# A change to a kernel

A Trainium2 kernel in Tile. Each change is traced through the code before it is run; then its result is given, and at the end why.

## The inputs

The reference program's inputs, by name, type and shape:

~~~text
x: float32 [4, 32, 128, 128]
L0_conv_norm1_w: float32 [1]
L0_conv_norm1_b: float32 [1]
L0_conv_Kcw: float32 [1, 32, 32, 17, 2]
L0_conv_Ksw: float32 [32, 1]
L0_conv_Qcw: float32 [1, 32, 32, 17, 2]
L0_conv_Qsw: float32 [32, 1]
L0_conv_Vcw: float32 [1, 32, 32, 17, 2]
L0_conv_Vsw: float32 [32, 1]
L0_conv_Pcw: float32 [32, 1, 64, 33, 2]
L0_conv_Psw: float32 [1, 32]
L0_conv_attn_w: float32 [1]
L0_conv_attn_b: float32 [1]
L0_conv_norm2_w: float32 [1]
L0_conv_norm2_b: float32 [1]
L0_conv_m0cw: float32 [1, 1, 64, 33, 2]
L0_conv_m0sw: float32 [1, 1]
L0_conv_m1cw: float32 [1, 1, 64, 33, 2]
L0_conv_m1sw: float32 [1, 1]
L0_conv_mon_w: float32 [1]
L0_conv_mon_b: float32 [1]
L1_attn_W1: float32 [256, 16]
L1_attn_b1: float32 [16]
L1_attn_w2: float32 [16, 1]
L1_attn_b2: float32 [1]
L1_ffn_router_w: float32 [128, 8]
L1_ffn_router_b: float32 [8]
L1_ffn_expert_w: float32 [8, 128, 128]
L1_ffn_expert_b: float32 [8, 128]
~~~

## The kernel

This version passes the check below. Parts that the changes do not touch are left out, as marked.

~~~python
import numpy as np
import concourse.bass as bass
import concourse.tile as tile
from concourse import mybir
from concourse.masks import make_identity
F32 = mybir.dt.float32
AF = mybir.ActivationFunctionType
ALU = mybir.AluOpType
AX = mybir.AxisListType
PSUM = bass.MemoryType.PSUM
P = 128
B, T, H, C = 4, 32, 128, 128
NH = 32
KX, KY = 64, 33
# ... lines 15 to 20 left out
NE = 8
IC = 1024
NB = IC // P
# ... lines 24 to 28 left out
def _constants():
# ... lines 30 to 34 left out
    rows = np.concatenate([c, -s, -c], 1)
# ... lines 36 to 48 left out
    twice_p = np.where(p[:, None] % 64 == 0, 1.0, 2.0)
    half = [(p[:, None] < 64).astype(np.float64), (p[:, None] >= 64).astype(np.float64)]
    rows_of = np.concatenate([twice_p * half[0], twice_p * half[1], *half], 1)
    same = (p[:, None] % 32 == np.arange(32)[None, :]).astype(np.float64)
    block = (p[:, None] // 32 == np.arange(4)[None, :]).astype(np.float64)
    eye = np.eye(32)
    comb = np.zeros((4, 32, 3, 32))
# ... lines 56 to 60 left out
    of_group = p[:, None] // 4 == np.arange(32)[None, :]
    by_p = np.concatenate(
        [rows, inv_rows, cols1, cols2, *mcol, same, block, twice_p, rows_of, comb.reshape(P, 96), halves, group, of_group / 4],
# ... lines 64 to 67 left out
KR = 64 + KY
NCONST = 192 + 128 + 2 * NX + 3 * KR + 32 + 4 + 1 + 4 + 96 + 64 + P + 32
NM = KX * KY
NK = 13
def _signs():
    groups = []
    a = 0
    for m in GROUP_SIZES:
        s = np.zeros((A + 1, 2**m), np.float32)
# ... lines 77 to 79 left out
        groups.append(s)
        a += m
    groups[0][A] = 1.0
    return np.concatenate(groups, 1)
def _inv_std(nc, small, out, var, eps, nhalf):
    n = out.shape[1]
# ... lines 86 to 98 stand in the diff
            eng = nc.sync if g % 16 == 0 else nc.scalar
            eng.dma_start(out=xt[:, g : g + GI], in_=x[b, g : g + GI].rearrange("t w c -> w t c"))
        return xt
    loaded = load(0)
    cst = const.tile([P, NCONST], F32, name="cst")
    nc.sync.dma_start(out=cst, in_=by_p)
    icols = const.tile([KR, 2, P], F32, name="icols")
    nc.sync.dma_start(out=icols, in_=inv_cols)
    icol, icol_m = icols[: 2 * KY, 0], icols[:, 1]
    at = [0]
    def columns(n):
        at[0] += n
        return cst[:, at[0] - n : at[0]]
    rows = columns(192)
    inv = columns(128)
    cols1, cols2 = columns(NX), columns(NX)
    mcol, mcol_re, mcol_im = columns(KR), columns(KR), columns(KR)
    same, block, twice, rows_of = columns(32), columns(4), columns(1), columns(4)
    comb, halves, group, of_group = columns(96), columns(64), columns(P), columns(32)
# ... lines 118 to 124 stand in the diff
    nc.vector.memset(one_of_8, 0.0)
    nc.vector.memset(one_of_8[:, 7:8], 1.0)
    ones = const.tile([P, P], F32, name="ones")
    nc.vector.memset(ones, 1.0)
    mre, mim, cross = [], [], []
    for n in range(2):
        w = const.tile([KR, 2, KX], F32, name=f"mw{n}")
        nc.vector.memset(w, 0.0)
        m = const.tile([KR, 2, KX], F32, name=f"mm{n}", tag="mm")
# ... lines 134 to 136 left out
        for r in (0, 64):
            for k in (slice(1, 32), slice(33, 64)):
# ... lines 139 to 143 left out
        wi = const.tile([KR, 2, KX], F32, name=f"mi{n}")
        nc.vector.tensor_scalar(wi[:, 0], w[:, 1], -1.0, None, ALU.mult)
        nc.vector.tensor_copy(wi[:, 1], w[:, 1])
        mre.append(w[:, 0])
        mim.append(wi)
    cross = const.tile([KR, KX], F32, name="cross")
    nc.vector.tensor_scalar(cross, mre[1], twice[:KR], None, ALU.mult)
    w_re = const.tile([P, KA, NH], F32, name="w_re")
    w_im = const.tile([P, KA, NH], F32, name="w_im")
    qk = const.tile([NH, NH], F32, name="qk")
    gb = const.tile([P, 2, 2, NM], F32, name="gb")
    hs = const.tile([NH, 4], F32, name="hs")
    nc.scalar.dma_start(out=hs, in_=heads)
    ks, qs, vs, psw = (hs[:, i : i + 1] for i in range(4))
    pv = const.tile([2 * NH, 1], F32, name="pv")
    nc.scalar.dma_start(out=pv[:NH], in_=heads[:, 2:3])
    nc.scalar.dma_start(out=pv[NH:], in_=heads[:, 2:3])
    psw2 = const.tile([2 * NH, 1], F32, name="psw2")
    nc.scalar.dma_start(out=psw2[:NH], in_=heads[:, 3:4])
    nc.scalar.dma_start(out=psw2[NH:], in_=heads[:, 3:4])
    nc.vector.tensor_mul(pv, pv, psw2)
    work = [
        tc.tile_pool(name="l0_grp", bufs=2),
# ... lines 167 to 181 stand in the diff
        out = per_image(name)
        if isinstance(b, float) or b.shape[1] == 1:
            nc.vector.tensor_scalar(out, a, b, None, op)
# ... lines 185 to 187 left out
    def inv_std(name, var, n=T):
        ve, r, t = (one(f"{name}{k}", n) for k in ("_ve", "", "_t"))
        nc.vector.tensor_scalar(ve, var, 1e-5, None, ALU.add)
        nc.scalar.activation(r, ve, AF.Ln)
        nc.scalar.activation(r, r, AF.Exp, scale=-0.5)
# ... lines 193 to 197 left out
    def stats(name, st):
        pk = small.tile([P, 2, T], F32, name="pk", tag="pk")
        sq = small.tile([P, T, 2], F32, name="pk_sq", tag="pk_sq")
        nc.vector.tensor_tensor(pk[:, 0], st[:, :, 1], st[:, :, 4], ALU.add)
        nc.vector.tensor_tensor(pk[:, 1], st[:, :, 2], st[:, :, 5], ALU.add)
        nc.vector.tensor_mul(sq, st[:, :, 1::3], st[:, :, 1::3])
# ... lines 204 to 207 left out
        m = ps.tile([P, 2, T], F32, name="m", tag="wide")
# ... lines 209 to 214 left out
    def forward(images, c1, c2, take, change=None):
        n = c1.shape[1]
        z = grp.tile([P, GI, 192], F32, name="z", tag="z")
# ... lines 218 to 224 left out
        for k in range(0, GI, 4):
            px = ps.tile([P, 4, n], F32, name="px", tag="b")
# ... lines 227 to 230 left out
    def forward_rows(images, take):
        z = grp.tile([P, GI, 2, KX], F32, name="zr", tag="z")
        for k in range(0, GI, 4):
            pz = ps.tile([P, 4, P], F32, name="pz4", tag="a")
            for j in range(4):
                nc.tensor.matmul(pz[:, j], images[k + j], rows[:, :P], start=True, stop=True)
            evacuate(z[:, k : k + 4].rearrange("p t r x -> p t (r x)"), pz)
            px = ps.tile([KR, 4, 2, KX], F32, name="px4", tag="b")
            four = slice(k, k + 4)
# ... lines 240 to 243 left out
    def inverse_rows(spec, take):
        for k in range(0, GI, 4):
            pv2 = ps.tile([P, 4, P], F32, name="pv4", tag="a")
            for j in range(4):
                nc.tensor.matmul(pv2[:, j], spec[:, k + j], icol_m, start=True, stop=True)
            v = grp.tile([P, 4, P], F32, name="vr", tag="v", bufs=3)
            evacuate(v, pv2)
            four = ps.tile([P, 4, C], F32, name="four4", tag="b")
            nc.tensor.matmul(four, inv, v, start=True, stop=True)
            take(k, four)
    def inverse(spec, take):
        for k in range(0, GI, 4):
            pv2 = ps.tile([2 * KY, 4, P], F32, name="pv2", tag="a")
            for j in range(4):
                nc.tensor.matmul(pv2[:, j], spec[:, k + j], inv, start=True, stop=True)
            v = grp.tile([2 * KY, 4, P], F32, name="v", tag="v", bufs=3)
            evacuate(v, pv2)
            four = ps.tile([P, 4, C], F32, name="four", tag="b")
# ... lines 262 to 270 stand in the diff
        nc.tensor.matmul(m, matrix, src, start=True, stop=True)
        return m
    def one(name, n=1):
        return small.tile([P, n], F32, name=name, tag=name)
    def image_sums(b, xt):
        rows8 = ps.tile([64, 4, C], F32, name="rows8", tag="wide")
        for g in GROUPS:
            xx2 = grp.tile([P, GI, C], F32, name="xx2", tag="pr", bufs=6)
            nc.scalar.activation(xx2, xt[:, g : g + GI], AF.Square)
            for h in range(2):
                m = g // 4 + h
                for k, src in enumerate((xt[:, 4 * m : 4 * m + 4], xx2[:, 4 * h : 4 * h + 4])):
# ... lines 283 to 289 left out
        ev = grp.tile([64, 4, C], F32, name="ev", tag="v", bufs=3)
        nc.scalar.copy(ev, rows8)
        s12 = ps.tile([P, 2, 512], F32, name="s12", tag="wide")[:, :, :T]
        for j in range(4):
            for k in range(2):
                r = slice(32 * k, 32 * k + 8)
                nc.tensor.matmul(s12[:, k, j::4], ev[r, j], ident[r, r], start=True, stop=True)
        sv = small.tile([P, 2, T], F32, name="sv", tag="pk_sq")
# ... lines 298 to 306 left out
        gr, _ = inv_std("gn_r", gv, 1)
        gs = one("gs")
        nc.vector.tensor_mul(gs, gm, gr)
        both = small.tile([P, 2, 32], F32, name="both", tag="both")
        nc.vector.tensor_scalar(both[:, 0], of_group, gr, None, ALU.mult)
        nc.vector.tensor_scalar(both[:, 1], of_group, gs, -1.0, ALU.mult, ALU.mult)
        by_group = small.tile([P, 2, 32], F32, name="by_group", tag="by_group")
        nc.vector.tensor_copy(by_group, sums("bg", ones, both))
        n = 1 + 2 * KY
        colg = small.tile([P, 2, n], F32, name="colg", tag="colg")
# ... lines 317 to 328 left out
        y12 = small.tile([P, 2, T], F32, name="y12", tag="pk")
# ... lines 330 to 339 left out
        nc.vector.tensor_tensor(yv, my[:, 1], yv, ALU.subtract)
        yr, _ = inv_std("n1_r", yv)
        ysc = scalars(ALU.mult, "n1_s", yr, par[:, N1W : N1W + 1])
# ... lines 343 to 349 stand in the diff
        out = []
        for ri in range(2):
            t = prep.tile([NH, KX, KA], F32, name=f"{name}_{ri}", tag=f"{tag}_{ri}")
            nc.gpsimd.memset(t, 0.0)
            nc.vector.tensor_copy(t[:, 0:16, :], raw[:, 0:16, :, ri])
            nc.vector.tensor_copy(t[:, 48:64, :], raw[:, 16:32, :, ri])
            c0 = prep.tile([NH, KX], F32, name=f"{name}_c0_{ri}", tag=f"c0_{ri}")
            nc.vector.tensor_copy(c0, t[:, :, 0])
            op = ALU.add if ri == 0 else ALU.subtract
            nc.vector.tensor_tensor(t[:, 1:, 0], c0[:, 1:], c0[:, :0:-1], op)
            nc.vector.tensor_scalar(t[:, 1:, 0], t[:, 1:, 0], 0.5, None, ALU.mult)
            if ri == 1:
                nc.vector.memset(t[:, 0:1, 0], 0.0)
            out.append(t)
# ... lines 364 to 368 left out
    t1 = prep.tile([NH, KX, KA], F32, name="t1")
    t2 = prep.tile([NH, KX, KA], F32, name="t2")
    wd = prep.tile([NH, KA, 2, KX], F32, name="wd", tag="wd")
    for part, (a, b, c, d, op) in enumerate(
# ... lines 373 to 376 left out
    ):
# ... lines 378 to 384 left out
        dst = (w_re, w_im)[part]
# ... lines 386 to 405 left out
    def spectra_of_images(b, xt, normed):
        _, colg, m128, ysc = normed
# ... lines 408 to 424 left out
        for part in range(2):
# ... lines 426 to 435 left out
    def value_weights():
# ... lines 437 to 442 left out
        for ri, (b, d, op) in enumerate(
            ((v_re, v_im, ALU.subtract), (v_im, v_re, ALU.add))
        ):
            g = prep.tile([NH, KX, KY], F32, name=f"g{ri}", tag="wd")
            nc.scalar.activation(g, pw[:, :, :, ri], AF.Copy, scale=vs)
# ... lines 448 to 451 left out
            nc.sync.dma_start(out=gd[ri], in_=g.rearrange("n x y -> n (x y)"))
            for k in range(2):
                nc.sync.dma_start(
                    out=gb[:, k, ri],
                    in_=gd[ri, 16 * k : 16 * k + 16].unsqueeze(0).to_broadcast([8, 16, NM]),
                )
    def attention_weights(b, front):
        xx, xm, _ = front
        xs = per_image("xs")
        nc.vector.tensor_copy(xs, xx[:, :, 0])
        xp = ps.tile([P, KA, T], F32, name="xp", tag="wide")
        for y0, n in ((0, 16), (16, 1)):
            nc.scalar.copy(xp[:, y0 : y0 + n], xm[:, y0 : y0 + n])
        tt = [P, T, T]
        so = ps.tile([T, T], F32, name="so", tag="wide")
        xh = per_image("xh")
        nc.vector.tensor_scalar(xh, xs, 0.5, None, ALU.mult)
        for yy in range(KA, 32):
            nc.tensor.matmul(so, xx[:, :, 1 + KY + yy], xx[:, :, 1 + KY + yy], start=yy == KA, stop=False)
        nc.tensor.matmul(so, xh, xs, start=False, stop=True)
        sod = grp.tile([T, T, T], F32, name="sod", tag="pr", bufs=6)
        nc.vector.tensor_tensor(
            sod,
            ident[:T, :T].unsqueeze(2).to_broadcast([T, T, T]),
            so.unsqueeze(1).to_broadcast([T, T, T]),
            ALU.mult,
        )
        sp = ps.tile([P, T, 16], F32, name="sp", tag="b")
        for yy in range(KA):
            xs_p = xp[:, yy].unsqueeze(2).to_broadcast(tt)
            xs_s = xm[:, yy].unsqueeze(2).to_broadcast(tt)
            pa = grp.tile(tt, F32, name="pa", tag="pr", bufs=6)
# ... lines 484 to 493 stand in the diff
                nc.tensor.matmul(
                    sp[32 * j : 32 * j + 32],
                    wt[:, yy],
                    pp[:, :, 16 * h : 16 * h + 16],
                    start=yy == 0,
                    stop=yy == KA - 1,
                )
        spt = grp.tile([P, T, 16], F32, name="spt", tag="v", bufs=3)
        nc.scalar.copy(spt, sp)
        nn = [2 * NH, T, 16]
        sc = ps.tile(nn, F32, name="sc", tag="wide")
# ... lines 505 to 519 left out
        ph = grp.tile(nn, F32, name="ph", tag="pr", bufs=6)
        mx = small.tile([2 * NH, 16], F32, name="mx", tag="mx")
        nc.vector.tensor_reduce(mx, sc.rearrange("n s t -> n t s"), AX.X, ALU.max)
        nc.vector.tensor_tensor(ph, sc, mx.unsqueeze(1).to_broadcast(nn), ALU.subtract)
        nc.scalar.activation(ph, ph, AF.Exp)
        sm = small.tile([2 * NH, 16], F32, name="sm", tag="mx")
        nc.vector.tensor_reduce(sm, ph.rearrange("n s t -> n t s"), AX.X, ALU.add)
        nc.vector.reciprocal(sm, sm)
        nc.vector.tensor_tensor(ph, ph, sm.unsqueeze(1).to_broadcast(nn), ALU.mult)
        prd = dram.tile([2, T, 16, T], F32, name=f"prd_{b}")
        pr = big.tile([P, 4, 2, T], F32, name=f"pr_{b}", tag="prob")
# ... lines 531 to 539 left out
            eng.dma_start(
                out=pr[:, :, k], in_=prd[k].rearrange("(i s) n t -> (s n) i t", i=4)
            )
# ... lines 543 to 554 stand in the diff
        if b + 1 < B:
            loaded = load(b + 1)
        ph, pr = weights
        cp = per_image("cp")
        sel = scalars(ALU.mult, "sel", same, ysc)
        for h in range(2):
            r = slice(32 * h, 32 * h + 32)
            cm = ps.tile([P, T, 16], F32, name="cm", tag="a")
            nc.tensor.matmul(cm, pv[r].to_broadcast([NH, P]), ph[r], start=True, stop=True)
            cd = grp.tile([P, T, 16], F32, name="cd", tag="v", bufs=3)
            nc.vector.tensor_tensor(cd, cm, sel.unsqueeze(2).to_broadcast([P, T, 16]), ALU.mult)
# ... lines 566 to 568 left out
        nc.vector.tensor_add(cp, cp, same)
        bd = small.tile([P, 4, T], F32, name="bd", tag="bd")
        nc.vector.tensor_tensor(
            bd,
            block.unsqueeze(2).to_broadcast([P, 4, T]),
            cp.unsqueeze(1).to_broadcast([P, 4, T]),
            ALU.mult,
        )
        q = big.tile([P, T, C], F32, name=f"q_{b}", tag="q")
        def skips(c0):
            px = ps.tile([P, 4, P], F32, name="pxt", tag="a")
            for k in range(4):
                for j in range(4):
                    nc.tensor.matmul(
                        px[32 * j : 32 * j + 32, k],
                        xt[:, :, c0 + 4 * k + j],
                        ident,
# ... lines 586 to 588 left out
            xq = grp.tile([P, 4, P], F32, name="xq", tag="v", bufs=3)
            for k in range(4):
                g = c0 // 4 + k
                nc.scalar.activation(
# ... lines 593 to 596 left out
                    scale=by_group[:, 0, g : g + 1],
                )
            sk = ps.tile([P, 16, T], F32, name="sk", tag="b")
# ... lines 600 to 603 left out
            nc.scalar.copy(q[:, :, c0 : c0 + 16], sk.rearrange("w c t -> w t c"))
        both = big.tile([P, 2, NM], F32, name=f"rs_{b}", tag="spec")
        rs = both[:, 0].rearrange("p (x y) -> p x y", y=KY)
        at_c = 0
        for x0 in range(0, KX, NK):
            nk = min(NK, KX - x0)
            m = nk * KY
            po = ps.tile([P, NK * KY], F32, name="po", tag="a")[:, :m]
            for i in range(4):
                xb = late.tile([P, 2, NK * KY], F32, name="xb", tag="xb")[:, :, :m]
                for r in range(2):
                    nc.sync.dma_start(
                        out=xb[:, r],
                        in_=xd[8 * i : 8 * i + 8, r, x0 : x0 + nk]
                        .rearrange("s x y -> s (x y)")
                        .unsqueeze(1)
                        .to_broadcast([8, 16, m]),
                    )
                xw = ps.tile([P, 2, 512], F32, name="xw", tag="wide")[:, :, :m]
                for r in range(2):
                    nc.scalar.copy(xw[:, r], xb[:, r])
                for k in range(2):
# ... lines 626 to 635 stand in the diff
                                po[32 * j : 32 * j + 32],
                                pr[:, i, k],
                                u[:, r],
# ... lines 639 to 644 left out
            nc.scalar.copy(rs[:, x0 : x0 + nk].rearrange("p x y -> p (x y)"), po)
        yf = both[:, 1].rearrange("p (t r y) -> p t r y", t=T, r=2)
        for y0 in range(0, KY, 8):
            n = min(8, KY - y0)
            py = ps.tile([P, 8, 2, T], F32, name="py", tag="b")
            for k in range(n):
                for part in range(2):
                    nc.tensor.matmul(
                        py[64 * part : 64 * part + 64, k],
                        rs[:, :, y0 + k],
                        comb[:, 32 * part : 32 * part + 64],
# ... lines 656 to 659 left out
        st = grp.tile([P, T, 6], F32, name="st", tag="st")
        for g in GROUPS:
            def add_p(k, four):
                i = slice(g + k, g + k + 4)
                nc.vector.tensor_tensor(q[:, i], q[:, i], four, ALU.add)
                for t in range(g + k, g + k + 4):
                    nc.vector.bn_stats(st[:, t], q[:, t])
            inverse(yf[:, g : g + GI].rearrange("p t r y -> p t (r y)"), add_p)
        qm, qv = stats("q", st)
        qr, _ = inv_std("q_r", qv)
# ... lines 670 to 672 left out
        r2, _ = inv_std("r2", va)
# ... lines 674 to 681 left out
        def spectra(layer, src):
            spec = big.tile([KR, T, 2, KX], F32, name="spec", tag="spec")
            sq = big.tile([KR, 2, T // 2, 2, KX], F32, name="sqs", tag="yq"[layer])
            shape = [KR, 4, 2, KX]
# ... lines 686 to 691 left out
            for g in GROUPS:
                def weighted(k, px):
                    i = slice(g + k, g + k + 4)
                    part = grp.tile(shape, F32, name="part", tag="part", bufs=2)
# ... lines 696 to 703 left out
        def weighed(name, sq, weights=None):
            s = small.tile([KR, T // 2], F32, name=f"{name}_s", tag=f"{name}_s")
            for k in range(0, T // 2, 8):
                part = sq[:, k : k + 8]
# ... lines 708 to 721 left out
            m = ps.tile([P, T], F32, name="ms", tag="wide")
            for h in range(2):
                k = h + (0 if weights is None else 2)
                by_row = rows_of[:KR, k : k + 1].to_broadcast([KR, P])
# ... lines 726 to 742 left out
        gl = big.tile([P, T, C], F32, name=f"g_{b}", tag="y")
        st = grp.tile([P, T, 6], F32, name="st", tag="st")
        for g in GROUPS:
            def gelu(k, four):
                for j in range(4):
# ... lines 748 to 751 left out
                    nc.scalar.activation(
                        gl[:, t],
                        gl[:, t],
                        AF.Gelu,
                        bias=hb[:, t : t + 1],
                        scale=hs0[:, t : t + 1],
                    )
# ... lines 759 to 771 stand in the diff
        s1 = par[:, S1 : S1 + 1]
        nc.vector.tensor_mul(vc, vc, r1)
        nc.vector.tensor_scalar(vc, vc, s1, 2.0, ALU.mult, ALU.mult)
        nc.vector.tensor_mul(v1, v1, r1)
# ... lines 776 to 779 left out
        rm, _ = inv_std("rm", v1)
# ... lines 781 to 783 left out
        cq = scalars(ALU.mult, "cq", ra, qm)
        cg = scalars(ALU.mult, "cg", c2, glm)
        nc.vector.tensor_tensor(cq, cq, cg, ALU.add)
# ... lines 787 to 793 stand in the diff
                nc.scalar.activation(
                    gl[:, t],
                    gl[:, t],
                    AF.Identity,
                    bias=cq[:, t : t + 1],
                    scale=c2[:, t : t + 1],
                )
            nc.gpsimd.tensor_tensor(xr[:, i], xr[:, i], gl[:, i], ALU.add)
            def last(k, four):
                for j in range(4):
                    t = g + k + j
                    nc.vector.scalar_tensor_tensor(
                        xr[:, t], four[:, j], c3[:, t : t + 1], xr[:, t], ALU.mult, ALU.add
# ... lines 807 to 812 stand in the diff
    nc = tc.nc
    nblk = T
    pools = [
# ... lines 816 to 819 left out
        tc.tile_pool(name="l1_ps", bufs=1, space=PSUM),
    ]
    const, keys, work, small, ps = (p.__enter__() for p in pools)
    tc.keep_in_program_order(nc.scalar.preload_act_table_set("natural_log_exp_and_others"))
    ident = const.tile([P, P], F32, name="ident1")
    make_identity(nc, ident)
    par = const.tile([P, NSMALL], F32, name="par1")
    nc.sync.dma_start(out=par, in_=small_row.partition_broadcast(P))
    nhalf = const.tile([P, 1], F32, name="nhalf1")
    nc.vector.memset(nhalf, -0.5)
    wr = const.tile([P, NE], F32, name="wr")
    nc.sync.dma_start(out=wr, in_=router_w)
    we = const.tile([P, NE, C], F32, name="we")
    nc.scalar.dma_start(out=we, in_=expert_w.rearrange("e d c -> d e c"))
    later = const.tile([P, 2, P], F32, name="later")
    nc.gpsimd.memset(later, 1.0)
    nc.gpsimd.affine_select(
# ... lines 837 to 841 left out
        pattern=[[0, 2], [1, P]],
        channel_multiplier=-1,
    )
    rank = const.tile([P, NE], F32, name="rank")
    for e in range(NE):
        nc.vector.memset(rank[:, e : e + 1], float(NE - e))
    centre = const.tile([P, P + 1], F32, name="centre")
    nc.vector.tensor_scalar(centre[:, :P], ident, 1.0 / C, None, ALU.subtract)
    nc.vector.memset(centre[:, P:], 1.0 / C)
    def misc(name):
        return ps.tile([P, 512], F32, name=name, tag="m")
# ... lines 853 to 897 left out
    def norm_pieces(src, dst, nb, beside=True):
        st = small.tile([P, NB, 6], F32, name="st", tag="ln_st", bufs=3)
        mv = small.tile([P, NB, 2], F32, name="mv", tag="ln_mv", bufs=3)
        r = small.tile([P, NB], F32, name="r", tag="ln_r", bufs=3)
        mr = small.tile([P, NB], F32, name="mr", tag="ln_mr", bufs=3)
        engine = nc.gpsimd if beside else nc.vector
# ... lines 904 to 909 left out
        def scale():
# ... lines 911 to 921 left out
        after = [(NONE, 0.6, 0.0, lambda k=k: aggregate(k)) for k in range(0, nb, 4)]
# ... lines 923 to 956 left out
        sums, after = norm_pieces(xc, own_kx, NB, beside)
# ... lines 958 to 962 left out
    def finish(b, i0, nb, att):
# ... lines 964 to 966 left out
        def stat(tag):
            return small.tile([P, NB], F32, name=tag, tag=tag)[:, :nb]
# ... lines 969 to 986 left out
        hot1, hot2, wgt = (
            small.tile([P, NB, NE], F32, name=n, tag=n)[:, :nb] for n in ("hot1", "hot2", "wgt")
        )
        top1, top2, vm, w1 = (stat(n) for n in ("top1", "top2", "vm", "w1"))
        at = {}
# ... lines 992 to 998 left out
        def first():
# ... lines 1000 to 1035 left out
        sums, after = norm_pieces(xc, x2, nb)
# ... lines 1037 to 1061 left out
    live = {}
    def begin(c, beside=True):
        b, i0 = chunks[c]
        if i0 == 0:
            own = (keys.tile([P, nblk, C], F32, name=f"kx_{b}", tag="kx"),) + tuple(
                keys.tile([P, nblk * P], F32, name=f"{n}_{b}", tag=n) for n in ("ke", "kf")
            )
        else:
            own = state[c - 1][0]
        qs, norm, pieces = prepare(b, i0, own, beside)
        state[c] = (own, qs)
        return norm, pieces
    def operands(u, part):
        c, h, _, _, parts = units[u]
# ... lines 1076 to 1082 left out
    def products(u):
        todo = []
# ... lines 1085 to 1097 left out
        for o, _, _, k, q in sorted(todo, key=lambda t: (t[1] > 0, t[2])):
            nc.tensor.matmul(o, k, q, start=True, stop=True)
    def attend(u):
        c, h, _, is_last, parts = units[u]
# ... lines 1102 to 1125 left out
    norm_1, todo = begin(1, beside=False)
# ... lines 1127 to 1129 left out
    end, ended, ending, keeper = first_unit[1] - 1, [], [], []
    with tc.manual_schedule():
        for u in range(len(units) + 4):
            products(u)
            if u < len(units):
                lo = units[u][2]
# ... lines 1136 to 1139 left out
            if 0 <= u - 1 < len(units):
                v = u - 1
                lo = units[v][2]
# ... lines 1143 to 1149 left out
            if u < len(units):
                lo = units[u][2]
                r = live[u, "r"]
                nc.scalar.activation(r[:, :, lo:], r[:, :, lo:], AF.Exp, scale=-1.0)
            if 0 <= u - 2 < len(units):
                c, h, lo, _, parts = units[u - 2]
                e = live[u - 2, "e"]
                nc.scalar.activation(e[:, lo:], e[:, lo:], AF.Exp)
                if parts[0][0] >= chunks[c][1] + h * QB:
                    own = e[:, lo : lo + len(parts) * P].rearrange("p (k c) -> p k c", c=P)
                    nc.gpsimd.tensor_tensor(own, own, later[:, : len(parts)], ALU.mult)
            if 0 <= u - 4 < len(units):
                attend(u - 4)
                c, h, _, is_last, _ = units[u - 4]
# ... lines 1164 to 1168 left out
            if starts and u >= starts[0][0] and not todo:
                _, c, end = starts.pop(0)
                todo = sum(begin(c), [])
# ... lines 1172 to 1174 left out
            queues = sorted(ended, key=lambda p: len(p) <= 2 * NB)
            queues.insert(0 if hurry else 2, todo)
            pe, dve, pool = False, 0.0, 0.0
            for pieces in queues:
                while pieces:
                    kind, t_dve, t_pool, piece = pieces[0]
# ... lines 1181 to 1265 left out
~~~

## The check

Each version is built for the chip and then run in the instruction-level simulator with its race detector on. The run must end, and the outputs must be finite and agree with the reference within bounds. A version can fail by a data race, a semaphore race, a deadlock, NaN or inf, wrong values, a read of memory that it has not written, or a refusal by the build. The simulator fills memory that was never written with NaN and refuses most reads of bytes that still belong to an earlier tile. Tile gives a tile its slot at its first write; tiles of one tag take their slots in the order in which the code first writes them, while other ready work may be reordered; a deadlock over slots is found when the kernel is built.

## Change 1, to the kernel above

~~~diff
--- before.py
+++ after.py
@@ -86,13 +86,388 @@
     ve = small.tile([P, n], F32, name="ve", tag=f"ve{n}")
     nc.vector.tensor_scalar(ve, var, eps, None, ALU.add)
     nc.gpsimd.tensor_tensor(out, ve, nhalf.to_broadcast([P, n]), ALU.pow)
+def _rearranged(ids, pattern, sizes):
+    def groups(side):
+        out, inside = [], False
+        for tok in side.replace("(", " ( ").replace(")", " ) ").split():
+            if tok in "()":
+                inside = tok == "("
+                if inside:
+                    out.append([])
+            elif inside:
+                out[-1].append(tok)
+            else:
+                out.append([tok])
+        return out
+    left, right = (groups(side) for side in pattern.split("->"))
+    size = dict(sizes)
+    for names, n in zip(left, ids.shape):
+        known = int(np.prod([size[a] for a in names if a in size]))
+        for a in names:
+            if a not in size:
+                size[a] = n // known
+    flat = [a for names in left for a in names]
+    ids = ids.reshape([size[a] for a in flat])
+    ids = ids.transpose([flat.index(a) for names in right for a in names])
+    return ids.reshape([int(np.prod([size[a] for a in names])) for names in right])
+class _View:
+    def __init__(self, tile, part, ids, steps=()):
+        self.tile, self.part, self.ids, self.steps = tile, part, ids, steps
+    @property
+    def shape(self):
+        return [self.part[1] - self.part[0], *self.ids.shape]
+    def _view(self, ids, step, part=None):
+        return _View(self.tile, part or self.part, ids, self.steps + (step,))
+    def __getitem__(self, at):
+        if self.ids is None:
+            return self._view(None, ("__getitem__", (at,), {}))
+        rows, *rest = at if isinstance(at, tuple) else (at,)
+        lo, hi, _ = rows.indices(self.part[1] - self.part[0])
+        part = (self.part[0] + lo, self.part[0] + hi)
+        return self._view(self.ids[tuple(rest)], ("__getitem__", (at,), {}), part)
+    def rearrange(self, pattern, **sizes):
+        ids = self.ids
+        if ids is not None:
+            ids = _rearranged(ids[None], pattern, sizes)[0]
+        return self._view(ids, ("rearrange", (pattern,), sizes))
+    def unsqueeze(self, axis):
+        ids = self.ids if self.ids is None else np.expand_dims(self.ids, axis - 1)
+        return self._view(ids, ("unsqueeze", (axis,), {}))
+    def to_broadcast(self, shape):
+        ids = self.ids if self.ids is None else np.broadcast_to(self.ids, shape[1:])
+        return self._view(ids, ("to_broadcast", (shape,), {}))
+    def get(self):
+        v = self.tile.get()
+        for name, args, kw in self.steps:
+            v = getattr(v, name)(*args, **kw)
+        return v
+    def places(self):
+        if self.ids is None:
+            return np.zeros(1, int)
+        ids = self.ids[tuple(slice(None) if s else slice(0, 1) for s in self.ids.strides)]
+        return np.unique(ids // 512) if self.tile.space == "psum" else ids.ravel()
+    def rows(self):
+        return (0, P) if self.ids is None or self.tile.space == "psum" else self.part
+class _Tile:
+    def __init__(self, ring, space, n, make):
+        self.ring, self.space, self.make, self.real = ring, space, make, None
+        self.uses, self.readers, self.writer = [], [], np.full((4, n), -1)
+    def get(self):
+        if self.real is None:
+            self.real = self.make()
+        return self.real
+class _Ring:
+    def __init__(self, n):
+        self.n, self.free, self.held, self.queues = n, [0.0] * n, {}, {}
+    def allows(self, tile, first):
+        stage = tile.stage
+        if not self.free or self.queues[stage][0] is not tile:
+            return False
+        if stage == first or stage == min(s for s, q in self.queues.items() if q):
+            return True
+        others = sum(n for s, n in self.held.items() if s != first)
+        return others < (self.n if self.n < 3 else self.n // 2 + 1) - (self.n < 3)
+POOLS=[]
+class _Pool:
+    def __init__(self, pool, space, bufs):
+        self.pool, self.space, self.bufs, self.rings = pool, space, bufs, {}; POOLS.append(self)
+    def tile(self, shape, dtype, name, tag=None, bufs=None):
+        ring = self.rings.setdefault(tag or name, _Ring(bufs or self.bufs))
+        kw = {k: v for k, v in (("tag", tag), ("bufs", bufs)) if v is not None}
+        def make():
+            return self.pool.tile(shape, dtype, name=name, **kw)
+        if self.space == "dram":
+            return _View(_Tile(ring, "dram", 1, make), (0, P), None)
+        ids = np.arange(int(np.prod(shape[1:]))).reshape(shape[1:])
+        n = -(-ids.size // 512) if self.space == "psum" else ids.size
+        return _View(_Tile(ring, self.space, n, make), (0, shape[0]), ids)
+class _Op:
+    def __init__(self, n, ways):
+        self.n, self.ways, self.deps, self.users = n, ways, {}, []
+        self.stage = 0
+        self.start = self.end = None
+class _Engine:
+    def __init__(self, work, name):
+        self.work, self.name = work, name
+    def __getattr__(self, op):
+        return lambda *args, **kw: self.work.either((self.name, op, args, kw))
+TABLES = {AF.Ln: "log", AF.Exp: "log", AF.Gelu: "gelu"}
+class Work:
+    ENGINES = ("tensor", "vector", "scalar", "gpsimd", "sync")
+    def __init__(self, tc):
+        self.tc, self.nc, self.ops, self.stage = tc, tc.nc, [], 0
+        for name in self.ENGINES:
+            setattr(self, name, _Engine(self, name))
+    def pool(self, pool, space="sbuf", bufs=1):
+        return _Pool(pool, space, bufs)
+    def either(self, *ways):
+        op = _Op(len(self.ops), ways)
+        op.stage = self.stage
+        self.ops.append(op)
+        out, ins = set(), {}
+        for _, name, args, kw in ways:
+            to = kw["out"] if "out" in kw else args[0]
+            for v in (*args, *kw.values()):
+                if isinstance(v, _View):
+                    ins[id(v)] = v
+            out.add(id(to))
+        kinds = {w[0] for w in ways}
+        for key, v in ins.items():
+            t, q = v.tile, slice(v.rows()[0] // 32, -(-v.rows()[1] // 32))
+            ids = v.places()
+            if not t.uses or t.uses[-1] is not op:
+                t.uses.append(op)
+            before = np.unique(t.writer[q][:, ids])
+            for w in before[before >= 0]:
+                same = {k[0] for k in self.ops[w].ways} == kinds == {"tensor"}
+                self._after(op, self.ops[w], key not in out or not same)
+            if key in out:
+                hit = np.zeros(t.writer.shape, bool)
+                hit[q, ids] = True
+                left = []
+                for reader, rq, rids in t.readers:
+                    if reader is not op and hit[rq][:, rids].any():
+                        self._after(op, reader, False)
+                    if not hit[rq][:, rids].all():
+                        left.append((reader, rq, rids))
+                t.readers = left
+                t.writer[q, ids] = op.n
+            else:
+                t.readers.append((op, q, ids))
+        return op
+    @staticmethod
+    def _after(op, other, data):
+        if other is not op:
+            op.deps[other] = op.deps.get(other, False) or data
+    def give(self, op, way=0):
+        engine, name, args, kw = op.ways[way]
+        got = lambda v: v.get() if isinstance(v, _View) else v
+        f = getattr(getattr(self.nc, engine), name)
+        return f(*(got(v) for v in args), **{k: got(v) for k, v in kw.items()})
+    def flush(self):
+        tiles = {}
+        for op in self.ops:
+            ins = self.give(op, op.n % len(op.ways))
+            if op.ways[0][1] == "preload_act_table_set":
+                self.tc.keep_in_program_order(ins)
+            for t in self._tiles(op):
+                tiles[id(t)] = t
+        for t in tiles.values():
+            t.uses, t.readers = [], []
+            t.writer[:] = -1
+        self.ops = []
+    @staticmethod
+    def _tiles(op):
+        tiles = {}
+        for _, _, args, kw in op.ways:
+            for v in (*args, *kw.values()):
+                if isinstance(v, _View):
+                    tiles[id(v.tile)] = v.tile
+        return tiles.values()
+    @staticmethod
+    def _size(v):
+        return int(np.prod(v.shape[1:]))
+    def cost(self, way):
+        engine, name, args, kw = way
+        if name == "dma_start":
+            return 450.0 if engine == "sync" else 150.0, False
+        sb = lambda v: not isinstance(v, _View) or v.tile.space == "sbuf"
+        tensors = [v for v in (*args, *kw.values()) if hasattr(v, "shape")]
+        n = self._size(tensors[0])
+        ins = [v for v in tensors[1:] if self._size(v) > 1 or self._size(tensors[0]) == 1]
+        if engine == "scalar":
+            return (370.0 if "scale" in kw and hasattr(kw["scale"], "shape") else 200.0) + 0.834 * n, False
+        if engine == "gpsimd":
+            if name == "memset":
+                return 100.0 + 0.9 * n, False
+            return 170.0 + 2.15 * n, True
+        n = max(self._size(v) for v in tensors)
+        two = name in ("tensor_tensor", "tensor_mul", "tensor_add", "scalar_tensor_tensor")
+        if name == "memset":
+            return 60.0 + 0.5 * n, False
+        if name == "bn_stats":
+            return 280.0, False
+        if two:
+            full = [v for v in tensors[1:] if self._size(v) == self._size(tensors[0])]
+            locked = len(full) > 1 and all(sb(v) for v in full)
+        else:
+            locked = name in ("tensor_copy", "tensor_scalar") and all(sb(v) for v in tensors)
+            if locked:
+                return 120.0 + 0.55 * n, True
+        return 145.0 + (70.0 if name.startswith("scalar") else 0.0) + 1.04 * n, locked
+    def plan(self, rank):
+        ops = self.ops
+        for op in ops:
+            op.left = len(op.deps)
+            for d in op.deps:
+                d.users.append(op)
+            op.costs = [(0.0, False) if w[0] == "tensor" else self.cost(w) for w in op.ways]
+        rings, tiles = {}, {}
+        for op in ops:
+            op.new = None
+            for t in self._tiles(op):
+                if id(t) not in tiles:
+                    tiles[id(t)] = t
+                    t.todo = len(t.uses)
+                    rings[id(t.ring)] = t.ring
+                    t.stage = op.stage
+                    if t.real is not None:
+                        t.ring.free.pop()
+                        t.ring.held[t.stage] = t.ring.held.get(t.stage, 0) + 1
+                    else:
+                        op.new = t
+                        t.ring.queues.setdefault(t.stage, []).append(t)
+        todo = {}
+        for op in ops:
+            todo[op.stage] = todo.get(op.stage, 0) + 1
+        rank(ops)
+        ready = {e: [] for e in self.ENGINES}
+        free = dict.fromkeys(self.ENGINES, 0.0)
+        port = {"vector": 0.0, "gpsimd": 0.0}
+        pe = {"mode": None, "tiles": {}, "drain": 0.0}
+        table = ["log"]
+        order = []
+        def enter(op, at):
+            op.ready = at
+            for k, w in enumerate(op.ways):
+                ready[w[0]].append((op, k))
+        def ready_at(op):
+            at = 0.0
+            for d, data in op.deps.items():
+                if not data and d.engine == "tensor" == op.ways[0][0]:
+                    at = max(at, d.start)
+                elif not data and d.engine == op.ways[0][0] and len(op.ways) == 1:
+                    at = max(at, d.start)
+                else:
+                    at = max(at, d.end + 60.0)
+            return at
+        def begin(op, k):
+            e, name, args, kw = op.ways[k]
+            at = max(op.ready, free[e])
+            if op.new is not None:
+                if not op.new.ring.allows(op.new, min(todo)):
+                    return None
+                at = max(at, min(op.new.ring.free))
+            if e in port and (op.costs[k][1] or e == "gpsimd"):
+                at = max(at, port["gpsimd" if e == "vector" else "vector"])
+            return at
+        def run(op, k, at):
+            e, name, args, kw = op.ways[k]
+            op.engine, op.way = e, k
+            if op.new is not None:
+                ring = op.new.ring
+                ring.free.remove(min(ring.free))
+                ring.queues[op.stage].pop(0)
+                ring.held[op.stage] = ring.held.get(op.stage, 0) + 1
+            if e == "tensor":
+                out, st, mv = args[:3]
+                n, m = self._size(mv), self._size(st)
+                if name == "transpose":
+                    n, m = m, n
+                rows = st.part if isinstance(st, _View) else (0, st.shape[0])
+                cls = lambda x: 32 if x <= 32 else 64 if x <= 64 else P
+                mode = (cls(rows[1] - rows[0]), cls(m))
+                where = (rows[0] // 32, out.part[0] // 32)
+                if pe["mode"] != mode:
+                    at = max(at, pe["drain"]) + 100.0
+                    pe["mode"], pe["tiles"] = mode, {}
+                if mode == (P, P):
+                    at = max(at, pe["tiles"].get(0, 0.0))
+                    took = 2 * max(0.835 * n, 110.0 if m > 64 else 64.0)
+                    pe["tiles"][0] = at + took
+                    free[e] = at + took
+                else:
+                    at = max(at, pe["tiles"].get(where, 0.0))
+                    took = 2 * (max(0.835 * n, 60.0) + (105.0 if n > 200 else 63.0))
+                    pe["tiles"][where] = at + took
+                    free[e] = at + 14.0
+                pe["drain"] = max(pe["drain"], at + took)
+                op.start, op.end = at, at + took + 110.0
+            else:
+                took, locked = op.costs[k]
+                if e == "scalar" and len(args) > 2 and TABLES.get(args[2], table[0]) != table[0]:
+                    table[0] = TABLES[args[2]]
+                    at += 1283.0
+                op.start, op.end = at, at + took
+                free[e] = op.end
+                if e in port and (locked or e == "gpsimd"):
+                    port[e] = op.end
+                if name == "dma_start":
+                    v = next(v for v in (kw["out"], kw["in_"]) if isinstance(v, _View) and v.ids is not None)
+                    op.end = max(op.end, dma[0]) + 4.0 * self._size(v) * (v.part[1] - v.part[0]) / 190
+                    dma[0] = op.end
+                    op.end += 2000.0
+            order.append((op.start, len(order), op))
+            for e2 in {w[0] for w in op.ways}:
+                ready[e2] = [r for r in ready[e2] if r[0] is not op]
+            for t in self._tiles(op):
+                t.todo -= 1
+                if t.todo == 0:
+                    t.ring.held[t.stage] -= 1
+                    t.ring.free.append(max(u.end for u in t.uses) + 60.0)
+            todo[op.stage] -= 1
+            if not todo[op.stage]:
+                del todo[op.stage]
+            for u in op.users:
+                u.left -= 1
+                if u.left == 0:
+                    enter(u, ready_at(u))
+        dma = [0.0]
+        for op in ops:
+            if not op.left:
+                enter(op, 0.0)
+        for _ in ops:
+            best = None
+            for e in self.ENGINES:
+                soon = [(b, r) for r in ready[e] if (b := begin(*r)) is not None]
+                if not soon:
+                    continue
+                first = min(b for b, _ in soon)
+                b, r = min(
+                    (x for x in soon if x[0] <= first + 20.0), key=lambda x: (x[1][0].rank, x[0])
+                )
+                if best is None or b < best[0]:
+                    best = (b, r)
+            if best is None:
+                print("left", sum(o.start is None for o in ops))
+                for e in self.ENGINES:
+                    for o,k in ready[e][:12]:
+                        t=o.new
+                        nm=[n for p in POOLS for n,r in p.rings.items() if t is not None and r is t.ring]
+                        hold=[(x.uses[0].n,x.todo,len(x.uses)) for x in tiles.values() if t is not None and x.ring is t.ring and x.todo and (x.real is not None or x.uses[0].start is not None)]
+                        print(e,o.n,o.ways[0][1],nm,hold)
+                raise SystemExit
+            run(*best[1], best[0])
+        self.length = max(op.end for op in ops)
+        now = "log"
+        with self.tc.manual_schedule():
+            for _, _, op in sorted(order, key=lambda x: x[:2]):
+                args = op.ways[op.way][2]
+                if op.engine == "scalar" and len(args) > 2:
+                    want = TABLES.get(args[2], now)
+                    if want != now and want == "log":
+                        self.nc.scalar.preload_act_table_set("natural_log_exp_and_others")
+                    now = want
+                self.give(op, op.way)
+        self.ops = []
+def _to_end(ops):
+    for op in reversed(ops):
+        own = {"tensor": 300.0, "sync": 4000.0}.get(op.ways[0][0], op.costs[0][0])
+        op.path = own + 60.0 + max((u.path for u in op.users), default=0.0)
+        op.rank = -op.path
+def _as_given(ops):
+    for op in ops:
+        op.rank = op.n
 def layer0(
     tc, x, kcw, qcw, vcw, pcw, modes_w, modes_m, heads, small_row, by_p, inv_cols, dram, x1
 ):
-    nc = tc.nc
+    nc = Work(tc)
     pools = [tc.tile_pool(name="l0_const", bufs=1), tc.tile_pool(name="l0_ps", bufs=2, space=PSUM)]
     pools.append(tc.tile_pool(name="l0_x", bufs=2))
-    const, ps, images = (p.__enter__() for p in pools)
+    const, ps, images = (
+        nc.pool(p.__enter__(), *kind) for p, kind in zip(pools, ((), ("psum", 2), ("sbuf", 2)))
+    )
+    dram = nc.pool(dram, "dram")
     def load(b):
         xt = images.tile([P, T, C], F32, name=f"x_{b}", tag="x")
         for g in range(0, T, GI):
@@ -118,7 +493,7 @@
     par = const.tile([P, NSMALL], F32, name="par")
     nc.sync.dma_start(out=par, in_=small_row.partition_broadcast(P))
     ident = const.tile([P, P], F32, name="ident")
-    make_identity(nc, ident)
+    make_identity(tc.nc, ident.get())
     mean_w = const.tile([P, P], F32, name="mean_w")
     nc.vector.memset(mean_w, 0.5 / P)
     one_of_8 = const.tile([P, 39], F32, name="one_of_8")
@@ -167,15 +542,10 @@
         tc.tile_pool(name="l0_small", bufs=1),
         tc.tile_pool(name="l0_modes", bufs=1),
     ]
-    grp, small, modes = (p.__enter__() for p in work)
+    grp, small, modes = (nc.pool(p.__enter__(), "sbuf", n) for p, n in zip(work, (2, 1, 1)))
     pools += work
-    flip = [0]
     def evacuate(out, in_):
-        flip[0] = (flip[0] + 1) % 3
-        if flip[0]:
-            nc.scalar.copy(out, in_)
-        else:
-            nc.vector.tensor_copy(out, in_)
+        nc.either(("scalar", "copy", (out, in_), {}), ("vector", "tensor_copy", (out, in_), {}))
     def per_image(name):
         return small.tile([P, T], F32, name=name, tag=name)
     def scalars(op, name, a, b):
@@ -262,9 +632,7 @@
             for j in range(4):
                 nc.tensor.matmul(four[:, j], v[:, j], icol, start=True, stop=True)
             take(k, four)
-    def logarithms():
-        tc.keep_in_program_order(nc.scalar.preload_act_table_set("natural_log_exp_and_others"))
-    logarithms()
+    nc.scalar.preload_act_table_set("natural_log_exp_and_others")
     GROUPS = range(0, T, GI)
     def sums(name, matrix, src):
         m = ps.tile(list(src.shape), F32, name=name, tag="wide")
@@ -343,7 +711,7 @@
         return by_group, colg, m128, ysc
     normed = image_sums(0, loaded)
     prep_pool = tc.tile_pool(name="l0_prep", bufs=1)
-    prep = prep_pool.__enter__()
+    prep = nc.pool(prep_pool.__enter__())
     def padded(src, name, tag):
         raw = prep.tile([NH, 32, KA, 2], F32, name=f"{name}_raw", tag="raw", bufs=2)
         nc.sync.dma_start(out=raw, in_=src)
@@ -484,10 +852,10 @@
             pb = grp.tile(tt, F32, name="pb", tag="pr", bufs=6)
             for k, t in enumerate((pa, pb)):
                 other = xm[:, k * KA + yy].unsqueeze(1).to_broadcast(tt)
-                if k == 0 or yy % 3 == 2:
-                    nc.vector.tensor_tensor(t, xs_p, other, ALU.mult)
-                else:
-                    nc.gpsimd.tensor_tensor(t, xs_s, other, ALU.mult)
+                nc.either(
+                    ("vector", "tensor_tensor", (t, xs_p, other, ALU.mult), {}),
+                    ("gpsimd", "tensor_tensor", (t, xs_s, other, ALU.mult), {}),
+                )
             for j, (wt, pp, h) in enumerate(
                 (w, p, h) for w, p in ((w_re, pa), (w_im, pb)) for h in range(2)
             ):
@@ -543,12 +911,14 @@
         return ph, pr
     front = spectra_of_images(0, loaded, normed)
     value_weights()
+    nc.flush()
     prep_pool.__exit__(None, None, None)
     work = [tc.tile_pool(name="l0_big", bufs=1), tc.tile_pool(name="l0_xb", bufs=3)]
-    big, late = (p.__enter__() for p in work)
+    big, late = (nc.pool(p.__enter__(), "sbuf", n) for p, n in zip(work, (1, 3)))
     pools += work
     weights = attention_weights(0, front)
     for b in range(B):
+        nc.stage = 2 * b + 1
         xt = loaded
         by_group, _, _, ysc = normed
         xd = front[2]
@@ -626,10 +996,10 @@
                     for ri in range(2):
                         u = grp.tile([P, 2, NK * KY], F32, name="u", tag="pr", bufs=6)[:, :, :m]
                         gk = gb[:, k, ri, x0 * KY : x0 * KY + m].unsqueeze(1).to_broadcast([P, 2, m])
-                        if (2 * k + ri + 4 * i) % 8 in (1, 4, 6):
-                            nc.gpsimd.tensor_tensor(u, xb, gk, ALU.mult)
-                        else:
-                            nc.vector.tensor_tensor(u, xw, gk, ALU.mult)
+                        nc.either(
+                            ("vector", "tensor_tensor", (u, xw, gk, ALU.mult), {}),
+                            ("gpsimd", "tensor_tensor", (u, xb, gk, ALU.mult), {}),
+                        )
                         for r in range(2):
                             j = 2 * ri + r
                             nc.tensor.matmul(
@@ -759,13 +1129,16 @@
                     nc.vector.bn_stats(st[:, t], gl[:, t])
             inverse_rows(spec[:, g : g + GI].rearrange("p t r x -> p t (r x)"), gelu)
             add_attention(g)
-        logarithms()
         if b + 1 < B:
+            nc.stage = 2 * b + 2
             normed = image_sums(b + 1, loaded)
+            nc.stage = 2 * b + 1
         glm, glv = stats("gl", st)
         spec, sq = spectra(1, gl)
         if b + 1 < B:
+            nc.stage = 2 * b + 2
             front = spectra_of_images(b + 1, loaded, normed)
+            nc.stage = 2 * b + 1
         v1 = weighed("v1", sq[:, 0])
         vc = weighed("vc", sq[:, 1], cross)
         r1, _ = inv_std("r1", v1)
@@ -787,7 +1160,9 @@
         nc.vector.tensor_scalar(cq, cq, -1.0, par[:, AB : AB + 1], ALU.mult, ALU.add)
         nc.vector.tensor_scalar(cq, cq, par[:, MB : MB + 1], None, ALU.add)
         if b + 1 < B:
+            nc.stage = 2 * b + 2
             weights = attention_weights(b + 1, front)
+            nc.stage = 2 * b + 1
         for g in GROUPS:
             i = slice(g, g + GI)
             for t in range(g, g + GI):
@@ -807,6 +1182,7 @@
                     )
             inverse_rows(spec[:, i].rearrange("p t r x -> p t (r x)"), last)
             nc.sync.dma_start(out=x1[b, i].rearrange("t w c -> w t c"), in_=xr[:, i])
+    nc.plan(_as_given)
     for p in reversed(pools):
         p.__exit__(None, None, None)
 def layer1(tc, x1, w1t_in, signs, vec17, expert_w, expert_b, router_w, small_row, out):
~~~

### Trace

1. Hunks in order.
- Lines 86 on: new `_View`, `_Tile`, `_Ring`, `_Pool`, `Work`. Instructions are recorded, then emitted by `flush` (record order) or `plan` (modelled start order, inside `tc.manual_schedule()`).
- `layer0`: `nc = Work(tc)`; `const`, `ps` (ring 2), `images` (ring 2), `dram` wrapped.
- `make_identity(tc.nc, ident.get())`: immediate write.
- `grp`, `small`, `modes` wrapped (2, 1, 1); `evacuate` becomes scalar-or-vector.
- `logarithms()` becomes one recorded preload.
- `prep` wrapped.
- `pa`/`pb` (tag `pr`, 6): vector from `xs_p` (PSUM) or gpsimd from `xs_s`.
- `nc.flush()` before `prep` closes; `big` (1), `late` (3) wrapped.
- `u` (tag `pr`): vector from `xw` or gpsimd from `xb`.
- Stage numbers around the b+1 work; `nc.plan(_as_given)` at the end.

2. Do the views cover the printed uses? `__getitem__` calls `rows.indices`, so the first index must be a slice: `xt[:, g : g + GI]`, `ev[r, j]`, `px[32 * j : 32 * j + 32, k]` comply. `gd[ri, ...]` and `prd[k]` are DRAM views with `ids is None`, which return before that call. In `rearrange`, `ids[None]` gives the partition name size 1; for `"p t r x -> p t (r x)"` on [1, GI, 2, 64] the result is [1, GI, 128] and `[0]` drops the unit axis. `c0[:, :0:-1]` has a nonzero stride, so `places` keeps it whole. `sums` uses `list(src.shape)`, served by the property. `partition_broadcast` is called on `small_row`, a real argument. Uses in left-out lines cannot be checked.

3. Does `flush` price the preload? `cost` would index `tensors[0]` of an empty list for the preload, but only `plan` calls `cost`, and the preload is recorded before `nc.flush()`, which ends with `self.ops = []`. `flush` gives the instructions in the old order, with `op.n % len(op.ways)` choosing the engine of the only two-way instruction there, `evacuate`. Both ScalarE and VectorE read PSUM and write SBUF. `prep` tiles are created by `get()` inside `flush`, before `prep_pool.__exit__`.

4. Engine legality of the new choices. The Trainium skill, "PSUM — Partial Sum Buffer", states that GpSimd cannot touch PSUM and that a VectorE instruction takes at most one tensor input from it. The gpsimd ways name `xs_s` (from `xm`), `other`, `xb`, `gk`: the operands of the old gpsimd branches, none from `ps`. The vector ways have one PSUM input each, `xs_p` or `xw`. `either` collects views of both ways in `ins`, so the modelled dependencies are a superset.

5. Is emission order faithful to data order? Tile derives its semaphores from the order of emission, so a reader emitted ahead of its writer would give an unwritten read or wrong values. `order` sorts on `(op.start, len(order))`. `ready_at` returns at least `d.start` for each dependency, `begin` takes `max(op.ready, free[e])`, and `run` only raises `at`. A user enters `ready` only when `u.left == 0`, so ties fall to the run index. Every recorded dependency is therefore emitted first.

6. Are all dependencies recorded? SBUF: quadrants `rows()[0] // 32` up to the ceiling of `rows()[1] / 32`, by element; `twice[:KR]` with KR = 97 gives quadrants 0 to 3. An in-place `nc.scalar.activation(ph, ph, AF.Exp)` has one key, counted as out; it still follows the earlier writer and the readers. PSUM: `ids // 512` over all partitions. `xw` is [P, 2, 512][:, :, :429]: r = 0 gives bank 0, r = 1 bank 1. `xp` has `(0, 16), (16, 1)` with T = 32: ids 0 to 511 and 512 to 543, banks 0 and 1. DRAM has one place per tile, so `prd` writers chain and readers follow the last. One gap: the reader filter drops a reader only when the write covers it wholly, and that write has then been ordered after it. Outputs are taken as `kw["out"]` or `args[0]`; a second output such as an accumulator would be recorded as a read, and none is printed. Writes to `x1` are untracked, but each `x1[b, i]` is a distinct region.

7. Accumulation groups. All matmuls into one bank of one tile chain by `t.writer`, so `so` keeps `start=yy == KA` first and `xh, xs` last; `sp` and `po` keep their record order. Other tiles' matmuls may interleave, but a PSUM tile is padded to whole banks and two live tiles share none. MATMULs complete in program order by the Trainium skill, "TensorE: Matmul & The Clock Gate". Row tiles: `cm` for h = 0, 1 is a fresh tile each time, and `s12[:, k]` puts k = 0, 1 in separate banks.

8. Can the planner stall and hit `raise SystemExit`? `allows` admits only the head of a stage's queue, and admits it freely if the stage is `first` or the lowest with a queue left. Ring of 1: `others < 1 - 1` is false, so a later stage waits until lower stages have taken all their tiles of that ring. Ring of 2: `others < 1`, so one slot is kept for the first stage. Ring of 6: `others < 4`; ring of 3: `others < 2`. Test stage 1 against stage 2 on tag `pk` (ring 1): stage 2 records `y12` in `image_sums(b + 1)`, stage 1 records `pk` in `stats("gl", st)` later; stage 1 takes its tiles first, and no printed stage-1 line reads `normed`, `front` or `weights` of b+1 before the next trip. `load(b + 1)` sits in stage 2b+1: for b = 0, `x_0` is real and popped from `free`, `x_1` takes the second slot; `x_2` (stage 3) needs `x_0` finished, a stage-1 matter.

9. Tiles that cross stages in one-slot rings include `by_group`, `n1_s` and `prob`. `pr_1` (stage 2) needs `pr_0` released by the stage-1 `po` matmuls, which depend on nothing of stage 2. `by_group` for b = 1 waits for `skips` of b = 0. `small.tile(..., tag="mx")` holds `mx` then `sm`, and `mx` is last read by the subtract before `sm` is written. Lower stages never wait on higher ones for data or for a one-slot ring in printed code. `t.ring.free.pop()` would fail only if more flushed tiles of a tag were reused than its slots, which the passing order excludes, since each is live across the flush point.

10. Does the real allocation agree with the model? `make()` runs at first use in sorted order. A new tile's start is at least `min(ring.free)`, which is the last use's end plus 60, so every use of the slot's previous holder is emitted before the first write; no ring ever has more than `n` tiles live in emission order. Correction to check: a flushed tile not used after the flush is absent from `tiles`, and all its uses precede the plan. Untagged `dram.tile` and `const.tile` use `name` as ring key and pass `name=name` on; `gd` naming is in left-out lines.

11. Activation tables. `logarithms()` in the loop is removed; `plan` emits a preload on each return from `"gelu"` to `"log"`. The Trainium skill, "ScalarE: Activation LUTs", says the back end places a load before any activation needing one. `TABLES.get(args[2], now)` needs `args[2]` hashable: ScalarE calls printed have the function there or only two arguments.

12. Weighing. No printed line leads to a fault. The riskiest part is the one-slot and two-slot rings under the reordered schedule, closed by `at = max(at, min(op.new.ring.free))` and `allows`; next the choice of gpsimd for `u`, closed by its operands `xb, gk`. Residual risk lies in left-out lines that a view might not support or that stall the planner. The forecast is a pass.

Verdict before the run: it passes the check (chance of passing: 62 in 100).

### Result

The version deadlocked.

~~~text
DeadlockException: Deadlock detected!
Tile x_2_618 (needed by I-619, InstDMACopy from kernel.py::246) is waiting for a slot of tag 'x' of pool 'l0_x' (bufs=2); all of that tag's slots are held by x_0_84, x_1_598.
Tile xb_643 (needed by I-644, InstDMACopy from kernel.py::246) is waiting for a slot of tag 'xb' (without tag= or offset=, a tile's tag is its name) of pool 'l0_xb' (bufs=3); all of that tag's slots are held by xb_614, xb_627, xb_634.
If the tiles on a line above must be live at the same time, raise bufs= for their tag or give some of them another tag.
  line 1623, in kernel: with tile.TileContext(nc) as tc, tc.tile_pool(
~~~

## Trying a fix

Two DMAs wait: I-619 for x_2_618, with both slots of tag x held by x_0_84 and x_1_598, and I-644 for xb_643, with xb_614, xb_627 and xb_634 holding all three. `load` writes a tile by several DMAs on disjoint slices; `xb` gets two, for `r` in range(2). `plan` sets `op.new` only on the first recorded one, so only it passes `allows` and waits for `ring.free`. `either` links ops that share places, so the sibling writes have no tie to it. They enter early, are emitted, and `get()` makes the real tile before the ring has a slot. The new `plan` call set this off. While `op.new` is set only on the first recorded use, a repair must order every other use of an unmade tile after it. `either` covers all tags, the split `xw` banks and `q` slices included.

~~~diff
--- before.py
+++ after.py
@@ -218,4 +218,6 @@
             if not t.uses or t.uses[-1] is not op:
                 t.uses.append(op)
+            if t.real is None:
+                self._after(op, t.uses[0], False)
             before = np.unique(t.writer[q][:, ids])
             for w in before[before >= 0]:
~~~

The op that carries `op.new` is `t.uses[0]`, so every other use now starts and is emitted after it, and the real tile is made when the ring grants a slot. The edges point backwards in record order and form no cycle. The risk is that writes which slipped past the rings now wait, so stages may block each other over `wide` or `pr` and reach `raise SystemExit`. A fault hidden behind the deadlock is also possible. A pass is somewhat likelier. Chance of passing: 66 in 100.

The patched version passed the check.

The run confirms the cause: one edge in `either` lets the version pass, with no planner stall or second fault shown, though the patched version was not run on a chip. The patch cures the fault for the check and keeps the planner. The edge asks for somewhat more than the order of emission needs: across engines, or for a two-way op, `ready_at` waits for `d.end + 60.0`, where the start of the first use would do.

## Why change 1 failed

The rule that decides is the check's: a tile takes its slot at its first write, in the order of emission. A model that grants slots on one instruction per tile has to emit that instruction before the tile's other uses. Before the change, code order kept each tile's DMAs together and put `load(b + 1)` inside trip b, after the last trip's uses of the slot that it takes. The build yields no kernel.

On a chip. The build stops while the instructions are being ordered, so no program exists and nothing reaches a chip.

The trace in hindsight. Step 10 went wrong: "A new tile's start is at least `min(ring.free)` ... no ring ever has more than `n` tiles live in emission order." It took the first recorded use to be the first emitted one.

Running `load(2)` through `either` would have shown it. For the second DMA, `t.writer[q][:, ids]` is all -1 and `readers` is empty, so `left` is 0 and it is ready at 0.0.

Step 6 asked "Are all dependencies recorded?" and did not test disjoint writers of a fresh tile. Step 8's "`x_2` (stage 3) needs `x_0` finished" held for its first DMA only. Step 12's closing line, `at = max(at, min(op.new.ring.free))`, is not reached by the other DMAs, so its "No printed line leads to a fault" was false as well.

The patched version makes these bounds apply to all uses. The ring limits (0, 1, 2, 4) recount correctly. The trace named no second fault, and the run showed none.

To carry over. When a change reorders emission by its own model and gates slot allocation on one instruction per tile, take each tile that several instructions write in disjoint parts and check that every writer is ordered behind the gated one.
